# A change to a kernel

A Trainium2 kernel in raw Bass. Each change is traced through the code before it is run; then its result is given, and at the end why.

## The inputs

From the reference program:

~~~python
kernel_name = 'mk_adj_resnorm_d4_adj_512_1c36ef'
~~~

The reference program's inputs, by name, type and shape:

~~~text
x: float32 [128, 128, 512]
adj: float32 [128, 128]
L0_gnn_b: float32 [128]
L1_gnn_W: float32 [512, 512]
L1_gnn_a: float32 [1024, 1]
L1_gnn_beta: float32 [1]
L2_gnn_weight: float32 [512, 512]
L2_gnn_bias: float32 [512]
L3_gnn_Wq: float32 [512, 512]
L3_gnn_bq: float32 [512]
L3_gnn_Wk: float32 [512, 512]
L3_gnn_bk: float32 [512]
L3_gnn_Wv: float32 [512, 512]
L3_gnn_bv: float32 [512]
~~~

## The kernel

This version passes the check below. Parts that the changes do not touch are left out, as marked.

~~~python
from contextlib import ExitStack
import concourse.bass as bass
from concourse import mybir
F32 = mybir.dt.float32
F32R = mybir.dt.float32r
ALU = mybir.AluOpType
ACT = mybir.ActivationFunctionType
AX = mybir.AxisListType
GRAPHS, NODES, FEATS = 128, 128, 512
P = 128
KC = FEATS // P
HEAD = 64
GROUP = 2
BUFS = 2 * GROUP
CHUNKS = KC // GROUP
TILES = 2 * GROUP
EPS = 1e-5
SLOPE = 0.2
SCALE = 1.0 / 8.0
MASKED = -1.0e9 / SCALE
BLOCK = 32
SCATTER = 16 * (P // BLOCK)
HEAD_ROWS = (slice(0, HEAD), slice(HEAD, P))
L_LOAD = -3
L_EDGE = 0
L_ATT = 1
L_GAT = 2
L_GCN = 3
L_TR = 4
L_V = 5
L_QK = GROUP + 4
L_PV = L_QK + 1
L_ON = L_PV + 1
L_OUT = L_PV + 1
WARM = -(-(L_OUT + 2) // BUFS) * BUFS
LOOP_END = WARM + (GRAPHS + L_LOAD - WARM) // BUFS * BUFS
SLOTS = GRAPHS + L_OUT
class Slot:
    def __init__(self, base, offset):
        self.base, self.offset = base, offset
    def on(self, lag):
        return not isinstance(self.base, int) or 0 <= self.base + self.offset - lag < GRAPHS
    def first(self, lag):
        return isinstance(self.base, int) and self.base + self.offset == lag
    def graph(self, lag):
        return self.base + (self.offset - lag)
    def buf(self, lag, count):
        return (self.offset - lag) % count
    def part(self, lag):
        return (self.offset - lag) % GROUP
    def wait(self, eng, sem, lag, ago=0, each=1):
        value = self.base + (self.offset - lag - ago + 1)
        if not isinstance(self.base, int):
            eng.wait_ge(sem, value * each)
        elif min(value, GRAPHS) > 0:
            eng.wait_ge(sem, min(value, GRAPHS) * each)
    def wait_last(self, eng, *jobs):
        for sem, lag, ago in jobs:
            if Slot(self.base, self.offset - ago).on(lag):
                Slot(self.base, self.offset - ago).wait(eng, sem, lag)
                return
def slots(eng, emit):
    for s in range(WARM):
        emit(Slot(s - s % BUFS, s % BUFS))
    with eng.Fori(0, (LOOP_END - WARM) // BUFS) as turn:
        for c in range(BUFS):
            emit(Slot(turn * BUFS + WARM, c))
    for s in range(LOOP_END, SLOTS):
        emit(Slot(s - s % BUFS, s % BUFS))
def graph_layers_kernel(nc, x, adj, l0_b, l1_w, l1_a, l1_beta, l2_w, l2_bias,
                        wq, bq, wk, bk, wv, bv, out):
    ctx = ExitStack()
    with ctx:
        def sb(name, shape, dt=F32):
            return ctx.enter_context(nc.sbuf_tensor(name, shape, dt))
        def scratch(name, tiles):
            return nc.dram_tensor(name, (tiles, P, P), F32, kind="Internal").ap()
        def sem(name):
            return ctx.enter_context(nc.semaphore(name))
# ... lines 80 to 83 left out
        adj_t_hi, adj_t_lo = sb("adj_t_hi", [P, P], F32R), sb("adj_t_lo", [P, P], F32R)
        ident = sb("ident", [P, P])
        beta_i = sb("beta_i", [P, P])
        mask = sb("mask", [P, P])
# ... lines 88 to 118 left out
        probs = sb("probs", [P, 2, CHUNKS, TILES, P])
        probs_b = probs[:, 1, :, :, :].rearrange("p c t n -> p (c t n)")
        probs_t = sb("probs_t", [P, CHUNKS, TILES, P])
        o_t = sb("o_t", [P, GROUP * CHUNKS * P])
        o_norm = sb("o_norm", [P, GROUP, CHUNKS * P])
        z0 = sb("z0", [P, 2, P])
        att_e = sb("att_e", [P, 2, P])
# ... lines 126 to 144 left out
        neg_mean = sb("neg_mean", [P, GROUP])
        sc_nmax = sb("sc_nmax", [P, CHUNKS, TILES])
        sc_sum = sb("sc_sum", [P, 2, CHUNKS * TILES])
        sc_inv = sb("sc_inv", [P, CHUNKS * TILES])
        rot = [ctx.enter_context(nc.psum_tensor(f"rot{n}", [P, 512], F32)) for n in range(4)]
        score_bank = [ctx.enter_context(nc.psum_tensor(f"score{n}", [P, 512], F32)) for n in range(2)]
        s2_bank = ctx.enter_context(nc.psum_tensor("s2_bank", [P, 512], F32))
        att_bank = ctx.enter_context(nc.psum_tensor("att_bank", [P, 512], F32))
        PAIR = GROUP * P
        q_bank = (rot[0], score_bank[0])
        k_bank = (rot[2], score_bank[1])
        def score_tile(c, g, h):
            return score_bank[h][:, (c * GROUP + g) * P:(c * GROUP + g + 1) * P]
        stage = [probs[:, :, :, :, :].rearrange("p a b t n -> p (a b t n)").rearrange("p (k n) -> p k n", k=KC),
                 v_sb[:, :, :]]
        a_rows = x4[:, 0:2, :]
        wa_tmp = x4[:, 2:4, :]
        adj_in, a_in, const_in = sem("adj_in"), sem("a_in"), sem("const_in")
        w_in = [sem(f"w_in{n}") for n in range(2)]
        w_hi_done, w_lo_done = sem("w_hi_done"), sem("w_lo_done")
        adj_hi_done, x_hi_done, x_lo_done = sem("adj_hi_done"), sem("x_hi_done"), sem("x_lo_done")
        ident_zero, ident_done, consts_done = sem("ident_zero"), sem("ident_done"), sem("consts_done")
        u2_done = sem("u2_done")
        wa_done = sem("wa_done")
        q_part_done, k_part_done = sem("q_part_done"), sem("k_part_done")
        ot_scattered, ot_in = sem("ot_scattered"), sem("ot_in")
        ot_hbm = scratch("ot_hbm", GROUP * CHUNKS)
        x3_b_done, xt_scattered, xt_in = sem("x3_b_done"), sem("xt_scattered"), sem("xt_in")
        xt_hbm = scratch("xt_hbm", KC)
        probs_b_done, pt_scattered, pt_in = sem("probs_b_done"), sem("pt_scattered"), sem("pt_in")
        pt_hbm = scratch("pt_hbm", CHUNKS * TILES)
        setup_mm, setup_copied = sem("setup_mm"), sem("setup_copied")
        x_loaded = [sem(f"x_loaded{n}") for n in range(4)]
        out_stored = [sem(f"out_stored{n}") for n in range(GROUP)]
        (s2_mm, q_mm, y1_mm, k_mm, att_t_mm, z1_mm, y2_mm, pv_mm, edge_mm, score_mm,
         z2_mm, v_mm) = (sem(n) for n in (
            "s2_mm", "q_mm", "y1_mm", "k_mm", "att_t_mm", "z1_mm", "y2_mm",
            "pv_mm", "edge_mm", "score_mm", "z2_mm", "v_mm"))
        (z0_done, q_done, y1_hi_done, att_exp, k_done, att_t_done, e1_done,
         y2_hi_done, score_exp, xt_hi_done, v_done, out_done) = (sem(n) for n in (
            "z0_done", "q_done", "y1_hi_done", "att_exp", "k_done", "att_t_done",
            "e1_done", "y2_hi_done", "score_exp", "xt_hi_done", "v_done", "out_done"))
        (lrelu_done, att_max_done, att_nmax_done, y1_lo_done, att_inv_done, att_n_done,
         r1_done, y2_lo_done, o_t_done, o_norm_done, inv_done, edge_max_done, edge_c_done,
         edge_s_done, edge_b_done, x1_done, dots_done,
         x2_done, r2_done, xt_lo_done, x3_done) = (sem(n) for n in (
            "lrelu_done", "att_max_done", "att_nmax_done", "y1_lo_done",
            "att_inv_done", "att_n_done", "r1_done", "y2_lo_done",
            "o_t_done", "o_norm_done", "inv_done", "edge_max_done", "edge_c_done", "edge_s_done", "edge_b_done",
            "x1_done", "dots_done", "x2_done",
            "r2_done", "xt_lo_done", "x3_done"))
        score_nmax_done = [sem(f"score_nmax_done{h}") for h in range(2)]
        st_done = {n: sem(f"st_done{n}") for n in "0123"}
        mv_done = {n: sem(f"mv_done{n}") for n in "0123"}
        ve_done = {n: sem(f"ve_done{n}") for n in "0123"}
        rs_done = {n: sem(f"rs_done{n}") for n in "0123"}
        (e1m_done, r1_sum_done, x2b_done, x4_init, x4_done) = (sem(n) for n in (
            "e1m_done", "r1_sum_done", "x2b_done", "x4_init", "x4_done"))
        neg_mean_done, out_shift_done = sem("neg_mean_done"), sem("out_shift_done")
        w_order = ["w1", "w2", "wv", "wq", "wk"]
        w_dram = {"w1": l1_w, "w2": l2_w, "wq": wq, "wk": wk, "wv": wv}
        block = ctx.enter_context(nc.Block())
        @block.sync
        def _(sp):
            def load(graph, buf):
                sp.dma_start(x_in[:, buf, :], x[bass.ds(graph, 1), :, :].rearrange("b i c -> i (b c)"))\
                  .then_inc(x_loaded[buf], 16)
            def scatter(hbm, blocks, landed):
                for a in range(P // BLOCK):
                    rows = slice(a * BLOCK, (a + 1) * BLOCK)
                    sp.dma_start(hbm.rearrange("n (b r) p -> r (n b) p", r=BLOCK)[:, :, rows],
                                 blocks[rows, :].rearrange("r (m c) -> r m c", c=BLOCK)).then_inc(landed, 16)
            def gather(tiles, hbm, landed):
                sp.dma_start(tiles, hbm.rearrange("n q p -> q n p")).then_inc(landed, 16)
            def load_weight(n):
                sp.dma_start(stage[n % 2], w_dram[w_order[n]].rearrange("(k p) n -> p k n", p=P))\
                  .then_inc(w_in[n % 2], 16)
            sp.dma_start(adj_sb[:, :], adj).then_inc(adj_in, 16)
            sp.dma_start(a_rows, l1_a.rearrange("(t n) o -> o t n", t=2).to_broadcast([P, 2, FEATS]),
                         allow_slow_non_contiguous=True).then_inc(a_in, 16)
            load_weight(0)
            load(0, 0)
            for dst, src in ((b0_col[:, :], l0_b.rearrange("(p o) -> p o", o=1)),
                             (beta_col[:, :], l1_beta.rearrange("(p o) -> p o", o=1).to_broadcast([P, 1])),
                             (qb_col[:, :], bq.rearrange("(k p) -> p k", p=P)),
                             (kb_col[:, :], bk.rearrange("(k p) -> p k", p=P)),
                             (bias2[:, :], l2_bias.rearrange("(o n) -> o n", o=1).to_broadcast([P, FEATS])),
                             (bv_row[:, :], bv.rearrange("(o n) -> o n", o=1).to_broadcast([P, FEATS]))):
                sp.dma_start(dst, src, allow_slow_non_contiguous=True).then_inc(const_in, 16)
            for n in range(1, -L_LOAD):
                load(n, n % 4)
                if n == 1:
                    load_weight(1)
            def emit(slot):
                if slot.on(L_PV):
                    slot.wait(sp, probs_b_done, L_PV)
                    scatter(pt_hbm, probs_b, pt_scattered)
                    slot.wait(sp, pt_scattered, L_PV, each=SCATTER)
                    gather(probs_t[:, :, :, :].rearrange("p c t n -> p (c t) n"), pt_hbm, pt_in)
                if slot.on(L_LOAD):
                    buf = slot.buf(L_LOAD, 4)
                    slot.wait(sp, x_lo_done, L_LOAD, 4)
                    slot.wait(sp, x1_done, L_LOAD, 4)
                    load(slot.graph(L_LOAD), buf)
                for n in range(2, len(w_order)):
                    if slot.first(n - 1):
                        sp.wait_ge(w_lo_done, n - 1)
                        sp.dma_start(stage[n % 2], w_dram[w_order[n]].rearrange("(k p) n -> p k n", p=P))\
                          .then_inc(w_in[n % 2], 16)
                if slot.on(L_TR):
                    slot.wait(sp, x3_b_done, L_TR)
                    scatter(xt_hbm, x3_b, xt_scattered)
                    slot.wait(sp, xt_scattered, L_TR, each=SCATTER)
                    gather(xt_f[:, :, :], xt_hbm, xt_in)
                if slot.on(L_PV):
                    slot.wait(sp, x4_done, L_PV, 1)
                    slot.wait(sp, o_t_done, L_PV)
                    scatter(ot_hbm, o_t, ot_scattered)
                    slot.wait(sp, ot_scattered, L_PV, each=SCATTER)
                    gather(o_norm[:, :, :].rearrange("p g (c e) -> p (g c) e", e=P), ot_hbm, ot_in)
                if slot.on(L_OUT) and slot.part(L_OUT) == GROUP - 1:
                    first = slot.buf(L_OUT, BUFS) // GROUP * GROUP
                    slot.wait(sp, out_done, L_OUT)
                    for g in range(GROUP):
                        sp.dma_start(out[bass.ds(slot.graph(L_OUT + GROUP - 1 - g), 1), :, :].rearrange("b i c -> i (b c)"),
                                     x4[:, first + g, :]).then_inc(out_stored[g], 16)
            slots(sp, emit)
            for g in range(GROUP):
                sp.wait_ge(out_stored[g], 16 * GRAPHS // GROUP)
        @block.gpsimd
        def _(pool):
            pool.memset(ident[:, :], 0.0).then_inc(ident_zero, 1)
            pool.memset(half_neg[:, :], -0.5).then_inc(ident_zero, 1)
            pool.memset(eps_col[:, :], EPS).then_inc(ident_zero, 1)
            pool.memset(neg_one[:, :], -1.0).then_inc(ident_zero, 1)
            pool.wait_ge(ident_zero, 4)
            pool.affine_select(out=ident[:, :], in_=ident[:, :], compare_op=ALU.not_equal, fill=1.0,
                               base=0, pattern=[[-1, P]], channel_multiplier=1).then_inc(ident_done, 1)
            def split_weight(n):
                pool.wait_ge(w_hi_done, n + 1)
                pool.tensor_tensor(weights[w_order[n]][1][:, :, :], stage[n % 2],
                                  weights[w_order[n]][0][:, :, :].bitcast(F32), ALU.subtract)\
                   .then_inc(w_lo_done, 1)
            def add_eps(slot, n, lag, count=1):
                slot.wait(pool, mv_done[n], lag)
                var = mv[n][:, slot.buf(lag, 2) if count == 1 else 0, :].rearrange("p (g t) -> p g t", t=2)[:, :, 1]
                pool.tensor_tensor(ve[n][:, :], var, eps_col[:, 0:1].to_broadcast([P, count]), ALU.add)\
                    .then_inc(ve_done[n], count)
            def power(slot, n, lag, count=1):
                slot.wait(pool, ve_done[n], lag)
                pool.tensor_tensor(rs[n][:, slot.buf(lag, 2) if count == 1 else 0, :], ve[n][:, :],
                                   half_neg[:, 0:1].to_broadcast([P, count]), ALU.pow)\
                    .then_inc(rs_done[n], count)
            def low_x(slot):
                if slot.on(L_EDGE):
                    slot.wait(pool, x_hi_done, L_EDGE)
                    slot.wait(pool, edge_mm, L_EDGE, 1)
                    pool.tensor_tensor(x_lo[:, :], x_in[:, slot.buf(L_EDGE, 4), :], x_hi[:, :].bitcast(F32),
                                       ALU.subtract).then_inc(x_lo_done, 1)
            def emit(slot):
                if slot.on(L_ON):
                    k, first = slot.part(L_ON), slot.buf(L_ON, BUFS) // GROUP * GROUP
                    res = x4[:, first:first + GROUP, k * CHUNKS * P:(k + 1) * CHUNKS * P]
                    slot.wait(pool, o_norm_done, L_ON)
                    if k == 0:
                        slot.wait(pool, x4_init, L_ON - (GROUP - 1))
                    pool.tensor_tensor(res, res, o_norm[:, :, :], ALU.add).then_inc(x4_done, 1)
                if slot.on(L_GCN):
                    slot.wait(pool, x2_done, L_GCN)
                    slot.wait(pool, r2_done, L_GCN, 1)
                    pool.tensor_tensor(x2b[:, :], x2[:, slot.buf(L_GCN, 2), :], bias2[:, :], ALU.add)\
                        .then_inc(x2b_done, 1)
                if slot.on(L_GAT):
                    slot.wait(pool, e1_done, L_GAT)
                if slot.on(L_EDGE) and slot.on(L_QK):
                    add_eps(slot, "0", L_EDGE)
                if slot.on(L_GAT):
                    pool.tensor_scalar(e1[:, :], e1[:, :], 1.0, -1.0, ALU.min, ALU.add)\
                        .then_inc(e1m_done, 1)
                if slot.on(L_OUT) and slot.part(L_OUT) == GROUP - 1:
                    add_eps(slot, "3", L_OUT, GROUP)
                    mean = mv["3"][:, 0, :].rearrange("p (g t) -> p g t", t=2)[:, :, 0]
# ... lines 327 to 329 left out
                if slot.on(L_GAT):
# ... lines 331 to 333 left out
                    pool.tensor_tensor(r1[:, b2, :], r1[:, b2, :], e1[:, :], ALU.add)\
                        .then_inc(r1_sum_done, 1)
                if slot.on(L_OUT) and slot.part(L_OUT) == GROUP - 1:
                    power(slot, "3", L_OUT, GROUP)
                if slot.on(L_EDGE) and slot.on(L_QK):
                    power(slot, "0", L_EDGE)
                if slot.on(L_OUT) and slot.part(L_OUT) == GROUP - 1:
                    slot.wait(pool, neg_mean_done, L_OUT)
                    slot.wait(pool, rs_done["3"], L_OUT)
                    slot.wait(pool, out_done, L_OUT, GROUP)
                    pool.tensor_tensor(out_shift[:, :], neg_mean[:, :], rs["3"][:, 0, :], ALU.mult)\
                        .then_inc(out_shift_done, GROUP)
                if slot.on(L_EDGE) and not slot.on(L_QK):
                    add_eps(slot, "0", L_EDGE)
                    power(slot, "0", L_EDGE)
# ... lines 349 to 371 left out
        def _(act):
            def split_weight(n):
                act.wait_ge(w_in[n % 2], 16 * (n // 2 + 1))
                act.activation(weights[w_order[n]][0][:, :, :], stage[n % 2], ACT.Copy).then_inc(w_hi_done, 1)
            act.wait_ge(setup_mm, 1)
            act.activation(adj_t_hi[:, :], att_bank[:, 0:P], ACT.Copy).then_inc(adj_hi_done, 1)
            def biased(dst, src, bias):
                return act.activation(dst, src, ACT.Identity, bias=bias)
            def exponentials(slot, h):
                par = slot.buf(L_QK, 2)
                slot.wait(act, score_nmax_done[h], L_QK)
                for c in range(CHUNKS):
                    for g in range(GROUP):
                        t, i = g * 2 + h, (g * CHUNKS + c) * 2 + h
                        ins = act.activation(probs[:, 0, c, t, :], score_tile(c, g, h),
                                             ACT.Exp, bias=sc_nmax[:, c, t:t + 1], scale=-1.0,
                                             accum_out=sc_sum[:, par, i:i + 1])
                return ins
            def round_x(slot):
                if slot.on(L_EDGE):
                    b4 = slot.buf(L_EDGE, 4)
                    act.wait_ge(x_loaded[b4], (slot.graph(L_EDGE) - b4) * 4 + 16)
                    slot.wait(act, edge_mm, L_EDGE, 1)
                    slot.wait(act, x_lo_done, L_EDGE, 1)
                    act.activation(x_hi[:, :], x_in[:, b4, :], ACT.Copy).then_inc(x_hi_done, 1)
            def emit(slot):
                if Slot(slot.base, slot.offset - 1).on(L_V):
                    lag = L_V + 1
                    slot.wait(act, v_mm, lag)
                    slot.wait(act, pv_mm, L_PV, 1)
                    act.activation(v_sb[:, slot.buf(lag, BUFS), :], rot[3][:, :], ACT.Copy)\
                        .then_inc(v_done, 1)
                if slot.on(L_GAT):
                    slot.wait(act, z1_mm, L_GAT, 1)
                    slot.wait(act, y1_mm, L_GAT)
                    act.activation(y1_hi[:, :], rot[1][:, :], ACT.Copy).then_inc(y1_hi_done, 1)
                if slot.on(L_ATT):
                    b2, b4 = slot.buf(L_ATT, 2), slot.buf(L_ATT, 4)
                    slot.wait(act, s2_mm, L_ATT)
                    slot.wait(act, lrelu_done, L_ATT, 2)
                    act.activation(z0[:, b2, :], s2_bank[:, 0:P], ACT.Identity,
                                   bias=s1_col[:, b4:b4 + 1]).then_inc(z0_done, 1)
                if slot.on(L_QK):
                    slot.wait(act, q_mm, L_QK)
                    slot.wait(act, score_mm, L_QK, 1)
                    for c in range(CHUNKS):
                        chunk = slot.part(L_QK) * CHUNKS + c
                        ins = biased(q_sb[:, c, :], q_bank[c][:, PAIR:2 * PAIR], qb_col[:, chunk:chunk + 1])
                    ins.then_inc(q_part_done, 1)
                    slot.wait(act, k_mm, L_QK)
                    slot.wait(act, score_mm, L_QK, 1)
                    for c in range(CHUNKS):
                        chunk = slot.part(L_QK) * CHUNKS + c
                        ins = biased(k_sb[:, c, :], k_bank[c][:, PAIR:2 * PAIR], kb_col[:, chunk:chunk + 1])
                    ins.then_inc(k_part_done, 1)
                if slot.on(L_ATT):
                    b2, b4 = slot.buf(L_ATT, 2), slot.buf(L_ATT, 4)
# ... lines 429 to 432 left out
                if slot.on(L_GAT):
                    slot.wait(act, z1_mm, L_GAT)
                    slot.wait(act, r1_sum_done, L_GAT, 1)
                    act.activation(e1[:, :], rot[1][:, :], ACT.Exp).then_inc(e1_done, 1)
                if slot.on(L_GCN):
                    slot.wait(act, z2_mm, L_GCN, 1)
                    slot.wait(act, y2_mm, L_GCN)
                    act.activation(y2_hi[:, :], rot[2][:, :], ACT.Copy).then_inc(y2_hi_done, 1)
                if slot.on(L_ATT):
                    b2, b4 = slot.buf(L_ATT, 2), slot.buf(L_ATT, 4)
                    slot.wait(act, att_t_mm, L_ATT)
                    slot.wait(act, y1_mm, L_ATT, 2)
                    act.activation(att_t[:, b2, :], att_bank[:, 0:P], ACT.Copy).then_inc(att_t_done, 1)
                if slot.on(L_QK):
                    slot.wait(act, probs_b_done, L_QK, 1)
                    slot.wait(act, inv_done, L_QK, 2)
                    exponentials(slot, 0)
                round_x(Slot(slot.base, slot.offset + 1))
                for n in range(1, len(w_order)):
                    if slot.first(n - 1):
                        split_weight(n)
                if slot.on(L_QK):
                    exponentials(slot, 1).then_inc(score_exp, 1)
                if slot.on(L_TR):
                    buf = slot.buf(L_TR, BUFS)
                    slot.wait(act, xt_in, L_TR, each=16)
                    slot.wait(act, k_mm, L_QK)
                    slot.wait(act, v_mm, L_TR, BUFS)
                    act.activation(xt_hi[:, :, buf, :], xt_f[:, :, :], ACT.Copy).then_inc(xt_hi_done, 1)
                if slot.on(L_OUT) and slot.part(L_OUT) == GROUP - 1:
                    first = slot.buf(L_OUT, BUFS) // GROUP * GROUP
                    slot.wait(act, out_shift_done, L_OUT)
                    for g in range(GROUP):
                        act.activation(x4[:, first + g, :], x4[:, first + g, :], ACT.Identity,
                                       bias=out_shift[:, g:g + 1], scale=rs["3"][:, 0, g:g + 1])\
                           .then_inc(out_done, 1)
                if slot.on(L_EDGE):
                    e2, e4 = slot.buf(L_EDGE, 2), slot.buf(L_EDGE, 4)
# ... lines 471 to 478 left out
            act.wait_ge(setup_mm, 2)
            act.activation(u2[:, :], rot[2][:, :], ACT.Copy).then_inc(u2_done, 1)
            slots(act, emit)
        @block.vector
        def _(dve):
# ... lines 484 to 501 left out
            dve.tensor_scalar(mask[:, :], adj_sb[:, :], 0.0, MASKED, ALU.is_equal, ALU.mult)\
               .then_inc(consts_done, 1)
            dve.tensor_scalar(beta_i[:, :], ident[:, :], beta_col[:, 0:1], None, ALU.mult)\
               .then_inc(consts_done, 1)
            def statistics(n, src, g=0):
                dve.bn_stats(st[n][:, 6 * g:6 * g + 6], src).then_inc(st_done[n], 1)
            def aggregate(n, par, count=1):
                for g in range(count):
                    dve.bn_aggr(mv[n][:, par, 2 * g:2 * g + 2], st[n][:, 6 * g:6 * g + 6])\
                       .then_inc(mv_done[n], 1)
            def masked_minimum(h):
                for c in range(CHUNKS):
                    for g in range(GROUP):
                        tile, t = score_tile(c, g, h), g * 2 + h
                        ins = dve.tensor_tensor_reduce(out=tile, in0=tile, in1=mask[:, :], scale=-SCALE,
                                                       scalar=3.0e38, op0=ALU.add, op1=ALU.min,
                                                       accum_out=sc_nmax[:, c, t:t + 1])
                ins.then_inc(score_nmax_done[h], 1)
            def join_parts(dst, banks):
                for c, bank in enumerate(banks):
                    ins = dve.tensor_tensor(dst[:, c, :], bank[:, 0:PAIR], dst[:, c, :], ALU.add)
                return ins
            def dot_products(slot):
                buf = slot.buf(L_ATT, 4)
                if slot.first(L_ATT):
                    dve.wait_ge(setup_mm, 2)
                    dve.tensor_copy(u1[:, :], rot[1][:, :]).then_inc(setup_copied, 1)
                    dve.wait_ge(setup_copied, 2)
                    dve.wait_ge(u2_done, 1)
                slot.wait(dve, x1_done, L_ATT)
                for n, (u, s) in enumerate(((u1, s1_col), (u2, s2_col))):
                    ins = dve.tensor_tensor_reduce(out=dot_tmp[:, n, :], in0=x1[:, buf, :], in1=u[:, :],
                                                   scale=1.0, scalar=0.0, op0=ALU.mult, op1=ALU.add,
                                                   accum_out=s[:, buf:buf + 1])
                ins.then_inc(dots_done, 1)
            def emit(slot):
                e2, e4 = slot.buf(L_EDGE, 2), slot.buf(L_EDGE, 4)
                a2, g2, c2, t2 = (slot.buf(lag, 2) for lag in (L_ATT, L_GAT, L_GCN, L_TR))
                last = slot.on(L_OUT) and slot.part(L_OUT) == GROUP - 1
                if slot.on(L_PV):
                    slot.wait(dve, score_exp, L_PV)
                    slot.wait(dve, pt_scattered, L_PV, 1, SCATTER)
                    dve.transpose(probs_b[:, :], probs[:, 0, :, :, :].rearrange("p c t n -> p (c t n)"))\
                        .then_inc(probs_b_done, 1)
                if slot.on(L_ATT):
                    dot_products(slot)
                if slot.on(L_ON):
                    heads = o_norm[:, :, :].rearrange("p g (c d) -> p (g c) d", d=HEAD)
                    slot.wait(dve, ot_in, L_ON, each=16)
                    slot.wait(dve, inv_done, L_ON)
                    dve.tensor_tensor(heads, heads,
                                      sc_inv[:, :].unsqueeze(2).to_broadcast([P, CHUNKS * TILES, HEAD]),
                                      ALU.mult).then_inc(o_norm_done, 1)
                if slot.on(L_GAT):
                    slot.wait(dve, y1_hi_done, L_GAT)
                    dve.tensor_tensor(y1_lo[:, :], rot[1][:, :], y1_hi[:, :].bitcast(F32), ALU.subtract)\
                        .then_inc(y1_lo_done, 1)
                if slot.on(L_EDGE):
                    dve.wait_ge(x_loaded[e4], (slot.graph(L_EDGE) - e4) * 4 + 16)
                    statistics("0", x_in[:, e4, :])
                if slot.on(L_QK):
                    slot.wait(dve, q_part_done, L_QK)
                    join_parts(q_sb, q_bank).then_inc(q_done, 1)
                if slot.on(L_ATT):
                    slot.wait(dve, z0_done, L_ATT)
                    slot.wait(dve, att_exp, L_ATT, 2)
                    dve.scalar_tensor_tensor(out=att_e[:, a2, :], in0=z0[:, a2, :], scalar=SLOPE,
                                             in1=z0[:, a2, :], op0=ALU.mult, op1=ALU.max)\
                        .then_inc(lrelu_done, 1)
                if slot.on(L_PV):
                    slot.wait(dve, o_norm_done, L_PV, 1)
                    dve.reciprocal(sc_inv[:, :], sc_sum[:, slot.buf(L_PV, 2), :]).then_inc(inv_done, 1)
                if slot.on(L_ATT):
                    slot.wait(dve, lrelu_done, L_ATT)
# ... lines 576 to 603 left out
                if slot.on(L_ATT):
                    slot.wait(dve, att_exp, L_ATT)
                    dve.reciprocal(att_inv[:, a2:a2 + 1], att_sum[:, a2:a2 + 1]).then_inc(att_inv_done, 1)
                if last:
                    first = slot.buf(L_OUT, BUFS) // GROUP * GROUP
                    slot.wait(dve, x4_done, L_OUT)
                    for g in range(GROUP):
                        statistics("3", x4[:, first + g, :], g)
# ... lines 612 to 619 left out
                if slot.on(L_GAT):
                    slot.wait(dve, e1_done, L_GAT)
                    slot.wait(dve, x2_done, L_GAT, 2)
                    dve.scalar_tensor_tensor(out=r1[:, g2, :], in0=rot[1][:, :], scalar=0.0,
                                             in1=x1[:, slot.buf(L_GAT, 4), :], op0=ALU.max, op1=ALU.add)\
                        .then_inc(r1_done, 1)
                if last:
                    slot.wait(dve, st_done["3"], L_OUT)
                if slot.on(L_QK):
                    slot.wait(dve, score_mm, L_QK)
                    slot.wait(dve, score_exp, L_QK, 1)
                if slot.on(L_GCN):
                    slot.wait(dve, y2_hi_done, L_GCN)
                    dve.tensor_tensor(y2_lo[:, :], rot[2][:, :], y2_hi[:, :].bitcast(F32), ALU.subtract)\
                        .then_inc(y2_lo_done, 1)
                if last:
                    aggregate("3", 0, GROUP)
                if slot.on(L_QK):
                    masked_minimum(0)
                if slot.on(L_EDGE):
                    slot.wait(dve, edge_mm, L_EDGE)
                    dve.tensor_reduce(edge_max[:, :], rot[0][:, :], axis=AX.X, op=ALU.max)\
                        .then_inc(edge_max_done, 1)
                if slot.on(L_QK):
                    slot.wait(dve, score_mm, L_QK)
                    slot.wait(dve, score_exp, L_QK, 1)
                if slot.on(L_PV):
                    slot.wait(dve, pv_mm, L_PV)
                    slot.wait(dve, ot_scattered, L_PV, 1, SCATTER)
                    dve.transpose(o_t[:, :], rot[3][:, :]).then_inc(o_t_done, 1)
                if slot.on(L_QK):
                    masked_minimum(1)
                if slot.on(L_EDGE):
                    slot.wait(dve, edge_max_done, L_EDGE)
                    dve.tensor_scalar(edge_c[:, :], edge_max[:, :], b0_col[:, 0:1], 0.0, ALU.add, ALU.max)\
                        .then_inc(edge_c_done, 1)
                if slot.on(L_GAT):
                    slot.wait(dve, r1_sum_done, L_GAT)
                    statistics("1", r1[:, g2, :])
                if slot.on(L_GCN):
                    slot.wait(dve, z2_mm, L_GCN)
                    slot.wait(dve, x2b_done, L_GCN)
                    slot.wait(dve, x3_done, L_GCN, 1)
                    dve.tensor_tensor(r2[:, :], rot[1][:, :], x2b[:, :], ALU.add).then_inc(r2_done, 1)
                if slot.on(L_EDGE):
                    slot.wait(dve, edge_c_done, L_EDGE)
# ... lines 666 to 670 left out
                if slot.on(L_GCN):
                    slot.wait(dve, r2_done, L_GCN)
                    statistics("2", r2[:, :])
                if slot.on(L_GAT):
# ... lines 675 to 692 left out
        def _(pe):
            def three(outp, lhs, rhs, first, last):
                (lh, ll), (rh, rl) = lhs, rhs
                pe.matmul(outp, lh, rh, start=first, stop=False)
                pe.matmul(outp, lh, rl, start=False, stop=False)
                return pe.matmul(outp, ll, rh, start=False, stop=last)
            def dense(bank, lhs, w):
                for k in range(KC):
                    ins = three(bank[:, :], [a[:, k, :] for a in lhs], [b[:, k, :] for b in weights[w]],
                                k == 0, k == KC - 1)
                return ins
            pe.wait_ge(ident_done, 1)
            pe.wait_ge(adj_in, 16)
            pe.transpose(att_bank[:, 0:P], adj_sb[:, :], ident[:, :]).then_inc(setup_mm, 1)
            pe.wait_ge(setup_copied, 1)
            def weight_split(slot, w, lag):
                if slot.first(lag):
                    pe.wait_ge(w_lo_done, w_order.index(w) + 1)
            y1 = [a[:, :].rearrange("p (k n) -> p k n", k=KC) for a in (y1_hi, y1_lo)]
            y2 = [a[:, :].rearrange("p (k n) -> p k n", k=KC) for a in (y2_hi, y2_lo)]
            def projection(banks, w, slot):
                w_hi, w_lo = weights[w]
                first = slot.buf(L_QK, BUFS) // GROUP * GROUP
                for c, bank in enumerate(banks):
                    chunk = slot.part(L_QK) * CHUNKS + c
                    cols = slice(chunk * P, (chunk + 1) * P)
                    if c == 1:
                        slot.wait(pe, score_exp, L_QK, 1)
                    for k in range(KC):
                        pe.matmul(bank[:, 0:2 * PAIR], w_hi[:, k, cols],
# ... lines 723 to 728 left out
            def emit(slot):
                if slot.on(L_GAT):
                    g2, g4 = slot.buf(L_GAT, 2), slot.buf(L_GAT, 4)
                    slot.wait(pe, att_t_done, L_GAT)
                    if slot.first(L_GAT):
                        pe.wait_ge(setup_copied, 2)
                        pe.wait_ge(u2_done, 1)
                    slot.wait_last(pe, (r2_done, L_GCN, 1), (r1_done, L_GAT, 1))
                    slot.wait(pe, r1_done, L_GAT, 1)
                    for k in range(KC):
                        ins = pe.matmul(rot[1][:, k * P:(k + 1) * P], x1[:, g4, k * P:(k + 1) * P],
                                        att_t[:, g2, :], start=True, stop=True)
                    ins.then_inc(y1_mm, 1)
                if slot.on(L_QK):
                    weight_split(slot, "wk", L_QK)
# ... lines 744 to 747 left out
                if slot.on(L_ATT):
                    b4 = slot.buf(L_ATT, 4)
                    slot.wait(pe, dots_done, L_ATT)
                    slot.wait(pe, z0_done, L_ATT, 1)
                    pe.transpose(s2_bank[:, 0:P], s2_col[:, b4:b4 + 1].to_broadcast([P, P]), ident[:, :])\
                      .then_inc(s2_mm, 1)
                if slot.on(L_QK):
                    slot.wait_last(pe, (y2_lo_done, L_GCN, 1), (k_done, L_QK, 1))
                    projection(k_bank, "wk", slot).then_inc(k_mm, 1)
                if slot.on(L_GAT):
                    slot.wait(pe, y1_lo_done, L_GAT)
                    weight_split(slot, "w1", L_GAT)
                    dense(rot[1], y1, "w1").then_inc(z1_mm, 1)
                if slot.on(L_GCN):
                    slot.wait(pe, x2_done, L_GCN)
                    slot.wait_last(pe, (k_done, L_QK, 0), (y2_lo_done, L_GCN, 1))
                    for k in range(KC):
                        ins = pe.matmul(rot[2][:, k * P:(k + 1) * P], x2[:, slot.buf(L_GCN, 2), k * P:(k + 1) * P],
                                        adj_t[:, :], start=True, stop=True)
                    ins.then_inc(y2_mm, 1)
                if slot.on(L_QK):
                    slot.wait(pe, q_done, L_QK)
                    slot.wait(pe, k_done, L_QK)
                    for c in range(CHUNKS):
                        for g in range(GROUP):
                            cols = slice(g * P, (g + 1) * P)
                            for h, rows in enumerate(HEAD_ROWS):
                                ins = pe.matmul(score_tile(c, g, h), q_sb[rows, c, cols], k_sb[rows, c, cols],
                                                start=True, stop=True)
                    ins.then_inc(score_mm, 1)
                if slot.on(L_PV):
                    first = slot.buf(L_PV, BUFS) // GROUP * GROUP
                    slot.wait(pe, pt_in, L_PV, each=16)
                    slot.wait_last(pe, (v_done, L_V, 1), (o_t_done, L_PV, 1))
                    if slot.part(L_PV) == 0:
                        slot.wait(pe, v_done, L_PV - (GROUP - 1))
                    for g in range(GROUP):
                        for c in range(CHUNKS):
                            at = (g * CHUNKS + c) * P
                            for h, rows in enumerate(HEAD_ROWS):
                                col = (slot.part(L_PV) * CHUNKS + c) * P + h * HEAD
                                ins = pe.matmul(rot[3][rows, at:at + P], v_sb[:, first + g, col:col + HEAD],
                                                probs_t[:, c, g * 2 + h, :], start=True, stop=True)
                    ins.then_inc(pv_mm, 1)
                if slot.on(L_EDGE):
                    slot.wait(pe, x_lo_done, L_EDGE)
                    slot.wait_last(pe, (q_done, L_QK, 0), (edge_max_done, L_EDGE, 1))
                    three(rot[0][:, :], (adj_t_hi[:, :], adj_t_lo[:, :]), (x_hi[:, :], x_lo[:, :]), True, True)\
                        .then_inc(edge_mm, 1)
                    if slot.first(L_EDGE):
                        pe.wait_ge(wa_done, 2 * KC)
                        for n in range(2):
                            for k in range(KC):
                                ins = pe.transpose(rot[1 + n][:, k * P:(k + 1) * P],
                                                   wa_col[:, n * KC + k:n * KC + k + 1].to_broadcast([P, P]), ident[:, :])
                        ins.then_inc(setup_mm, 1)
                if slot.on(L_ATT):
                    slot.wait(pe, att_n_done, L_ATT)
                    slot.wait(pe, att_t_done, L_ATT, 1)
                    pe.transpose(att_bank[:, 0:P], att_n[:, slot.buf(L_ATT, 2), :], ident[:, :])\
                      .then_inc(att_t_mm, 1)
                if slot.on(L_GCN):
                    slot.wait(pe, y2_lo_done, L_GCN)
                    weight_split(slot, "w2", L_GCN)
                    slot.wait_last(pe, (r1_done, L_GAT, 0), (r2_done, L_GCN, 1))
                    dense(rot[1], y2, "w2").then_inc(z2_mm, 1)
                if slot.on(L_V):
                    buf = slot.buf(L_V, BUFS)
                    slot.wait(pe, xt_lo_done, L_V)
                    weight_split(slot, "wv", L_V)
                    slot.wait_last(pe, (o_t_done, L_PV, 0), (v_done, L_V, 1))
                    dense(rot[3], [a[:, :, buf, :] for a in (xt_hi, xt_lo)], "wv").then_inc(v_mm, 1)
            slots(pe, emit)
_INS = ["x", "adj", "L0_gnn_b", "L1_gnn_W", "L1_gnn_a", "L1_gnn_beta", "L2_gnn_weight", "L2_gnn_bias",
        "L3_gnn_Wq", "L3_gnn_bq", "L3_gnn_Wk", "L3_gnn_bk", "L3_gnn_Wv", "L3_gnn_bv"]
def kernel(**inputs):
# ... lines 824 to 829 left out
    for name in _INS:
        a = _np.ascontiguousarray(inputs[name])
        arrays[f"in_{name}"] = a
        args.append(nc.dram_tensor(f"in_{name}", a.shape, _mybir.dt.from_np(a.dtype), kind="ExternalInput").ap())
    args.append(nc.dram_tensor("out_x", (GRAPHS, NODES, FEATS), _mybir.dt.float32, kind="ExternalOutput").ap())
    graph_layers_kernel(nc, *args)
    r = _run(nc, [arrays], core_ids=[0])
    return r.results[0]["out_x"]
~~~

## The check

Each version is built for the chip and then run in the instruction-level simulator with its race detector on. The run must end, and the outputs must be finite and agree with the reference within bounds. A version can fail by a data race, a semaphore race, a deadlock, NaN or inf, wrong values, a read of memory that it has not written, or a refusal by the build. The simulator fills memory that was never written with NaN and refuses most reads of bytes that still belong to an earlier tile.

## Change 1, to the kernel above

~~~diff
--- before.py
+++ after.py
@@ -42,6 +42,8 @@
         return not isinstance(self.base, int) or 0 <= self.base + self.offset - lag < GRAPHS
     def first(self, lag):
         return isinstance(self.base, int) and self.base + self.offset == lag
+    def last(self, lag):
+        return isinstance(self.base, int) and self.base + self.offset - lag == GRAPHS - 1
     def graph(self, lag):
         return self.base + (self.offset - lag)
     def buf(self, lag, count):
@@ -172,6 +174,8 @@
         x3_b_done, xt_scattered, xt_in = sem("x3_b_done"), sem("xt_scattered"), sem("xt_in")
         xt_hbm = scratch("xt_hbm", KC)
         probs_b_done, pt_scattered, pt_in = sem("probs_b_done"), sem("pt_scattered"), sem("pt_in")
+        half_exp, last_pt_mm, last_pt_done = sem("half_exp"), sem("last_pt_mm"), sem("last_pt_done")
+        last_o_copied, last_o_mm = sem("last_o_copied"), sem("last_o_mm")
         pt_hbm = scratch("pt_hbm", CHUNKS * TILES)
         setup_mm, setup_copied = sem("setup_mm"), sem("setup_copied")
         x_loaded = [sem(f"x_loaded{n}") for n in range(4)]
@@ -236,7 +240,7 @@
                 if n == 1:
                     load_weight(1)
             def emit(slot):
-                if slot.on(L_PV):
+                if slot.on(L_PV) and not slot.last(L_PV):
                     slot.wait(sp, probs_b_done, L_PV)
                     scatter(pt_hbm, probs_b, pt_scattered)
                     slot.wait(sp, pt_scattered, L_PV, each=SCATTER)
@@ -256,7 +260,7 @@
                     scatter(xt_hbm, x3_b, xt_scattered)
                     slot.wait(sp, xt_scattered, L_TR, each=SCATTER)
                     gather(xt_f[:, :, :], xt_hbm, xt_in)
-                if slot.on(L_PV):
+                if slot.on(L_PV) and not slot.last(L_PV):
                     slot.wait(sp, x4_done, L_PV, 1)
                     slot.wait(sp, o_t_done, L_PV)
                     scatter(ot_hbm, o_t, ot_scattered)
@@ -446,7 +450,9 @@
                 if slot.on(L_QK):
                     slot.wait(act, probs_b_done, L_QK, 1)
                     slot.wait(act, inv_done, L_QK, 2)
-                    exponentials(slot, 0)
+                    half = exponentials(slot, 0)
+                    if slot.last(L_QK):
+                        half.then_inc(half_exp, 1)
                 round_x(Slot(slot.base, slot.offset + 1))
                 for n in range(1, len(w_order)):
                     if slot.first(n - 1):
@@ -538,7 +544,13 @@
                 e2, e4 = slot.buf(L_EDGE, 2), slot.buf(L_EDGE, 4)
                 a2, g2, c2, t2 = (slot.buf(lag, 2) for lag in (L_ATT, L_GAT, L_GCN, L_TR))
                 last = slot.on(L_OUT) and slot.part(L_OUT) == GROUP - 1
-                if slot.on(L_PV):
+                if slot.last(L_PV):
+                    for h, bank in enumerate((rot[1], s2_bank)):
+                        dve.wait_ge(last_pt_mm, h + 1)
+                        dve.tensor_copy(probs_t[:, :, h:TILES:2, :],
+                                        bank[:, :].rearrange("p (c g n) -> p c g n", c=CHUNKS, g=GROUP))\
+                           .then_inc(last_pt_done, 1)
+                if slot.on(L_PV) and not slot.last(L_PV):
                     slot.wait(dve, score_exp, L_PV)
                     slot.wait(dve, pt_scattered, L_PV, 1, SCATTER)
                     dve.transpose(probs_b[:, :], probs[:, 0, :, :, :].rearrange("p c t n -> p (c t n)"))\
@@ -547,9 +559,15 @@
                     dot_products(slot)
                 if slot.on(L_ON):
                     heads = o_norm[:, :, :].rearrange("p g (c d) -> p (g c) d", d=HEAD)
-                    slot.wait(dve, ot_in, L_ON, each=16)
+                    src = heads
+                    if slot.last(L_ON):
+                        src = rot[0][:, :].rearrange("p (m d) -> p m d", d=HEAD)
+                        dve.wait_ge(last_o_mm, 1)
+                        slot.wait(dve, x4_done, L_ON, 1)
+                    else:
+                        slot.wait(dve, ot_in, L_ON, each=16)
                     slot.wait(dve, inv_done, L_ON)
-                    dve.tensor_tensor(heads, heads,
+                    dve.tensor_tensor(heads, src,
                                       sc_inv[:, :].unsqueeze(2).to_broadcast([P, CHUNKS * TILES, HEAD]),
                                       ALU.mult).then_inc(o_norm_done, 1)
                 if slot.on(L_GAT):
@@ -646,7 +664,10 @@
                 if slot.on(L_PV):
                     slot.wait(dve, pv_mm, L_PV)
                     slot.wait(dve, ot_scattered, L_PV, 1, SCATTER)
-                    dve.transpose(o_t[:, :], rot[3][:, :]).then_inc(o_t_done, 1)
+                    if slot.last(L_PV):
+                        dve.tensor_copy(o_t[:, :], rot[3][:, :]).then_inc(last_o_copied, 1)
+                    else:
+                        dve.transpose(o_t[:, :], rot[3][:, :]).then_inc(o_t_done, 1)
                 if slot.on(L_QK):
                     masked_minimum(1)
                 if slot.on(L_EDGE):
@@ -777,7 +798,22 @@
                     ins.then_inc(score_mm, 1)
                 if slot.on(L_PV):
                     first = slot.buf(L_PV, BUFS) // GROUP * GROUP
-                    slot.wait(pe, pt_in, L_PV, each=16)
+                    if slot.last(L_PV):
+                        pe.wait_ge(r2_done, GRAPHS)
+                        pe.wait_ge(z0_done, GRAPHS)
+                        for h, bank in enumerate((rot[1], s2_bank)):
+                            if h == 0:
+                                pe.wait_ge(half_exp, 1)
+                            else:
+                                slot.wait(pe, score_exp, L_PV)
+                            for c in range(CHUNKS):
+                                for g in range(GROUP):
+                                    at = (c * GROUP + g) * P
+                                    ins = pe.transpose(bank[:, at:at + P], probs[:, 0, c, g * 2 + h, :], ident[:, :])
+                            ins.then_inc(last_pt_mm, 1)
+                        pe.wait_ge(last_pt_done, 2)
+                    else:
+                        slot.wait(pe, pt_in, L_PV, each=16)
                     slot.wait_last(pe, (v_done, L_V, 1), (o_t_done, L_PV, 1))
                     if slot.part(L_PV) == 0:
                         slot.wait(pe, v_done, L_PV - (GROUP - 1))
@@ -789,6 +825,11 @@
                                 ins = pe.matmul(rot[3][rows, at:at + P], v_sb[:, first + g, col:col + HEAD],
                                                 probs_t[:, c, g * 2 + h, :], start=True, stop=True)
                     ins.then_inc(pv_mm, 1)
+                    if slot.last(L_PV):
+                        pe.wait_ge(last_o_copied, 1)
+                        for m in range(GROUP * CHUNKS):
+                            ins = pe.transpose(rot[0][:, m * P:(m + 1) * P], o_t[:, m * P:(m + 1) * P], ident[:, :])
+                        ins.then_inc(last_o_mm, 1)
                 if slot.on(L_EDGE):
                     slot.wait(pe, x_lo_done, L_EDGE)
                     slot.wait_last(pe, (q_done, L_QK, 0), (edge_max_done, L_EDGE, 1))
~~~

### Trace

1. The hunks in order.
- `Slot.last(lag)`: true only for an int base when the job is 127.
- Five new semaphores: `half_exp`, `last_pt_mm`, `last_pt_done`, `last_o_copied`, `last_o_mm`.
- SP: the `probs_b`→`pt_hbm`→`probs_t` round trip is skipped for the last L_PV job.
- SP: the `o_t`→`ot_hbm`→`o_norm` round trip is skipped likewise.
- ACT: the last `exponentials(slot, 0)` raises `half_exp`.
- DVE: for the last L_PV job, two copies `rot[1]`/`s2_bank`→`probs_t` replace the block transpose.
- DVE: the last L_ON multiply reads `rot[0]` instead of `o_norm`.
- DVE: the last `o_t` is a plain copy of `rot[3]`, raising `last_o_copied` instead of `o_t_done`.
- PE: the last job transposes eight `probs` tiles into `rot[1]` and `s2_bank`.
- PE: four transposes of `o_t` go into `rot[0]` after the last PV matmuls.

2. Slot numbers. L_QK=6, L_PV=7, L_ON=L_OUT=8, GRAPHS=128, WARM=12. LOOP_END = 12 + 113//4*4 = 124 and SLOTS = 136. `last(L_QK)` is slot 133, `last(L_PV)` slot 134, `last(L_ON)` slot 135. All three lie in the unrolled tail 124..135, where the base is an int. In the Fori `last` is False, so `on and not last` leaves the loop body as it was. The DVE local `last` does not shadow the method `slot.last`.

3. Does any wait still expect the dropped increments? `probs_b_done` now ends at 127. ACT's `slot.wait(act, probs_b_done, L_QK, 1)` at slot 133 asks for 127. `pt_scattered` ends at 127*64, and its DVE wait now sits in the non-last branch. `ot_scattered` ends at 127*64, and the DVE wait at slot 134 with ago=1 asks for 127*64. `o_t_done` ends at 127: PE's `wait_last` at slot 134 finds L_V job 128 off and then asks `o_t_done` for 127. The L_V use stops at slot 132. `ot_in` at L_ON is waited for only when not last. All the counts are met.

4. Is `rot[1]` free when PE writes it in slot 134? Its printed users are y1, z1 and z2 on PE, with `y1_hi`, `e1`, `y1_lo`, `r1` and `r2` reading. `pe.wait_ge(r2_done, GRAPHS)` waits for the r2 of graph 127 (slot 130). That r2 waited for z2_mm; z2 was issued after `r1_done`, and r1 waits for `e1_done`, so the ACT reads are ordered as well. `s2_bank` is read by the ACT activation that raises `z0_done`, and 128 of those are awaited. Neither bank belongs to `q_bank`, `k_bank` or the score banks. Parts of emit are left out; the printed users settle this.

5. Is each `probs` tile written before PE reads it? h=0 uses t = 0, 2, after `half_exp`, which hangs on the last of the four h=0 activations. The Trainium skill's page on TensorE calls ACT strict FIFO, and the increment is attached to the engine instruction itself, so the earlier three are covered. For h=1, `slot.wait(pe, score_exp, L_PV)` asks for 128, raised by the last h=1 activation. While PE reads tiles 0 and 2, ACT may write tiles 1 and 3: other columns. No later job writes `probs`.

6. Layout of the copies. PE writes `at = (c*GROUP+g)*P`: c0g0 at 0, c0g1 at 128, c1g0 at 256, c1g1 at 384. The DVE view `p (c g n)` with 2, 2, 128 matches. The output `probs_t[:, :, h:TILES:2, :]` picks t = h, h+2, that is `g*2+h`. The old path block-transposed and then rearranged through DRAM into the full transpose of each tile; a PE transpose gives that too. Each transpose overwrites its own 128 columns, so the four in one bank do not accumulate, and all 512 columns are written before the copy.

7. Is `probs_t` free for the DVE write? Its last readers are the PV matmuls of job 126 in slot 133. DVE waited for `pv_mm` 127 in its own slot 133, before the `o_t` transpose. The gather of job 126 was awaited by PE through `pt_in`, before those matmuls. Then `pe.wait_ge(last_pt_done, 2)` stands before the new PV matmuls. The write is bracketed on both sides.

8. The removed DVE block also held `slot.wait(dve, score_exp, L_PV)`. Does the later `dve.reciprocal(sc_inv, sc_sum[...])` lose its order against ACT's `accum_out`? DVE now waits for `last_pt_mm` 2, raised by PE transposes issued after PE's own `score_exp` 128 wait. The chain ACT→PE→DVE carries the order. `sc_inv` itself is still guarded by `o_norm_done` 127.

9. `o_t` and `rot[3]`. DVE copies after `pv_mm` 128 and after `ot_scattered` 127*64, so the scatter of job 126 has finished reading `o_t`. PE waits for `last_o_copied` before reading it. PE writes `rot[0]`: the last user there is q of job 127, read by ACT (`q_part_done`) and then by DVE `join_parts` (`q_done`). PE waited for `q_done` 128 in slot 133 before the scores. Edge reads ended by slot 127 and precede q's reuse of the bank, whose own waits are partly left out.

10. Values at L_ON. Block m = g*CHUNKS+c of `o_t` is [feature, node]; transposed it is [node, feature] at column m*128, the position the gather gave `(g c) e`. Viewed with d=64 the index is m*2+h, the same order as `heads` and as `i = (g*CHUNKS+c)*2+h` in `sc_inv`. DVE waits for `last_o_mm`, then `x4_done` 127, so Pool has finished reading `o_norm` from job 126. This replaces SP's removed `x4_done` wait. One input is PSUM, the other SBUF, which is legal for VectorE.

11. Can the engines block one another? PE in slot 134 needs ACT's slot-133 exponentials, which need DVE's slot-133 minima and `probs_b_done` 127; nothing of slot 134. DVE starts slot 134 waiting for `last_pt_mm`, and PE gets there without any slot-134 DVE work. Next DVE takes L_ON of job 126, whose `ot_in` comes from SP's slot 133, then the reciprocal, then waits for `pv_mm`, which PE raises once `last_pt_done` is 2. PE then waits for `last_o_copied`, raised next. At slot 135 DVE needs `last_o_mm` and Pool's `x4_done` 127, both reachable. SP skips slot 134 and waits for `out_done` 128. There is no cycle.

12. Banks and semaphores: while DVE reads `rot[1]`, PE writes `s2_bank`; when PE writes `rot[3]` and `rot[0]`, DVE's reads of each are bounded by waits. Each new semaphore has one incrementing engine. Somewhat over a hundred semaphores are declared, against the 256 on the core, of which some are reserved. No SBUF or PSUM is added.

13. Forecast. No fault was found on any schedule. The riskiest new access is PE writing transposes into `rot[1]` and `s2_bank`, closed by `pe.wait_ge(r2_done, GRAPHS)` and `pe.wait_ge(z0_done, GRAPHS)`. A small doubt stays with the left-out lines and the stepped slice `h:TILES:2`. The version is expected to pass.

Verdict before the run: it passes the check (chance of passing: 88 in 100).

### Result

The version failed with a data race.

~~~text
RaceCondition: Single-core race (core 0)
WRITE(rs_3) without proper synchronization with prior op READ(rs_3) which is Activation instruction #2948, but this WRITE is only synchronized with Activation instructions through #2947.
Prior Instruction I-2515 : ACT Activation wait:S[out_shift_done]>=126 out=[dt.float32@x4_set:[[2048, 128], [1, 512]]] in=[dt.float32@x4_set:[[2048, 128], [1, 512]], dt.float32@out_shift_set:[[2, 128], [1, 1]], dt.float32@rs_3_set:[[4, 128], [1, 1]], 0] func=ActivationFunctionType.Identity  update:S[out_done]++1
Current Instruction I-1391 :  PL TensorTensor out=[dt.float32@rs_3_set:[[4, 128], [1, 2]]] in=[dt.float32@ve_3_set:[[2, 128], [1, 2]], dt.float32@half_neg_set:[[1, 128], [0, 2]]] op=AluOpType.pow  update:S[rs_done3]+=2
~~~

## Trying a fix

Pool's `power(slot, "3", L_OUT, GROUP)` overwrites `rs["3"]` while ACT may still read it as `scale`. The reader's wait, `out_shift_done` >= 126, places it in slot 133; the write is slot 135's. Pool is ordered only through #2947, the activation before it, which raises `score_exp`. Pool's own `out_done` wait stands after `power`, guarding only `out_shift`. Formerly SP waited for `out_done` 126 in slot 133, then issued slot 134's scatter and gather; `pt_in` carried that order through PE and DVE to Pool. The line `if slot.on(L_PV) and not slot.last(L_PV):` before the `probs_b` scatter cuts that chain, as does its twin for `o_t`. Pool needs `out_done` 126 before `power`. Moving the existing wait there covers both writes and keeps the shortened tail.

~~~diff
--- before.py
+++ after.py
@@ -339,4 +339,5 @@
                         .then_inc(r1_sum_done, 1)
                 if slot.on(L_OUT) and slot.part(L_OUT) == GROUP - 1:
+                    slot.wait(pool, out_done, L_OUT, GROUP)
                     power(slot, "3", L_OUT, GROUP)
                 if slot.on(L_EDGE) and slot.on(L_QK):
@@ -345,5 +346,4 @@
                     slot.wait(pool, neg_mean_done, L_OUT)
                     slot.wait(pool, rs_done["3"], L_OUT)
-                    slot.wait(pool, out_done, L_OUT, GROUP)
                     pool.tensor_tensor(out_shift[:, :], neg_mean[:, :], rs["3"][:, 0, :], ALU.mult)\
                         .then_inc(out_shift_done, GROUP)
~~~

In slot 135 the moved wait asks for 135 - 8 - 2 + 1 = 126, which both slot-133 activations have reached, so `rs["3"]` and `out_shift` are free. Slot 133's activations need only Pool's slot-133 `out_shift`, so no cycle appears, and the first pair asks for nothing. No space or semaphore is added. The remaining risk is another order that SP's skipped round trips supplied silently, perhaps in left-out lines. Chance of passing: 85 in 100.

The patched version passed the check.

The run bears out that Pool must be ordered after `out_done` 126 when it rewrites `rs["3"]`; the patched version was not run on a chip. This cures the fault and keeps the whole change. The same wait before `aggregate("3", 0, GROUP)` on DVE would also do, by the code. The forecast's "need only Pool's slot-133 `out_shift`" is false: ACT first passes `slot.wait(act, score_nmax_done[h], L_QK)`; no cycle follows.

## Why change 1 failed

The deciding rule is the checker's, from the message: a write needs a synchronised path from every earlier read by another engine of the bytes it overwrites. Before the change there were two such paths, through `pt_in` and `ot_in`; either gather alone would have carried the order to Pool. The Trainium skill's architecture page says engines synchronise only through semaphores and calls unsynced access a real hazard, so a chip could scale with overwritten values; how often was not measured.

The trace in hindsight. Step 3 counted only waits that would starve, and step 8 asked only about the wait in the removed DVE block. Step 10 replaced SP's `x4_done` wait, and step 11 let SP skip slot 134 with only deadlock in view. None asked what SP's earlier waits passed on through `ot_in` and `pt_in`.

No step visited `power(slot, "3", L_OUT, GROUP)`. Its printed body has no wait on ACT, and `rs[n]` is indexed 0 when `count` is 2, so reuse every pair is visible. Step 13's claim of no fault on any schedule is therefore false, and so is its forecast of a pass.

The order in step 4 holds, though not by a direct wait: at slot 130 `wait_last` finds L_GAT job 128 off and waits for `r2_done` 127, not `r1_done`. DVE issues the last `r1` at slot 129, before the `r2` that brings `r2_done` to 127, and the Trainium skill's page on TensorE calls VectorE's queue strict FIFO. Step 4's list of the printed users of `rot[1]` is incomplete: it leaves out the set-up transposes of `wa_col` and the `u1` copy, which PE waits for through `setup_copied` at its first L_GAT job, so they do no harm.

To carry over. When a change drops a DMA round trip or another signalled step, even for one job, list every wait that the issuing engine had already passed, and check which later accesses by other engines relied on the dropped increment for that order.
